# A change to a kernel

A Trainium2 kernel in raw Bass. Each change is traced through the code before it is run; then its result is given, and at the end why.

## The kernel

This version passes the check below. Parts that the changes do not touch are left out, as marked.

~~~python
from contextlib import ExitStack
import numpy as np
import concourse.bass as bass
from concourse import mybir
F32 = mybir.dt.float32
BF16 = mybir.dt.bfloat16
I32 = mybir.dt.int32
U32 = mybir.dt.uint32
ALU = mybir.AluOpType
ACT = mybir.ActivationFunctionType
AX = mybir.AxisListType
P = 128
EPS = 1e-5
MASKED = -1e30
ROUND = 1.5 * 2.0 ** 23
def decoder_layer(nc, x, ids, ctx_t, qkv_t, wo, gamma_beta, gate_t, w13_t, w2_lo_t, w2_hi_t, out):
    T, D = x.shape
    KD = D // P
    NT = T // P
    B = ids.shape[0]
    TB = NT // B
    S = T // B
    E2 = ctx_t.shape[2]
    VOCAB = 12500
    PER_EXPERT = VOCAB // E2
    E3 = gate_t.shape[2]
    TOPK = 2
    F3 = w13_t.shape[3] // 2
    F3R = F3 - P
    HALVES = 2
    BH = B // HALVES
    NT2H = T // P // HALVES + E2 - 1
    NT2 = HALVES * NT2H
    NT3 = TOPK * T // P + E3 - 1
    LOOP = 8
    FIRST = 6
    assert KD == 2 and TB == 2 and D == 256 and P < F3 <= 2 * P
    with ExitStack() as stack:
        def sb(name, shape, dt=F32):
            return stack.enter_context(nc.sbuf_tensor(name, shape, dt))
        def sem(name):
            return stack.enter_context(nc.semaphore(name))
        h2_dram = [nc.dram_tensor(f"h2_rows{h}", [T // HALVES, D], F32).ap() for h in range(HALVES)]
        y2_dram = nc.dram_tensor("y2_rows", [T + NT2 * P, D], F32).ap()
        h3_dram = nc.dram_tensor("h3_rows", [T, D], F32).ap()
        y3_dram = nc.dram_tensor("y3_rows", [TOPK * T + NT3 * P, D], F32).ap()
        bank = [stack.enter_context(nc.psum_tensor(f"bank{i}", [P, 512], F32)) for i in range(8)]
        ident = sb("ident", [P, P])
        ident_bf = sb("ident_bf", [P, P], BF16)
        causal_bf = sb("causal_bf", [P, S], BF16)
# ... lines 51 to 54 left out
        iota_part = sb("iota_part", [P, 1])
        iota_col = sb("iota_col", [P, TOPK * NT])
        pow_half = sb("pow_half", [P, TB])
        qkv_sb = sb("qkv_sb", [P, 3, KD, D])
        wo_sb = sb("wo_sb", [P, KD, D])
        gb_sb = sb("gb_sb", [P, 2, KD])
        qk_sb = sb("qk_sb", [P, KD, D])
        vo_sb = sb("vo_sb", [P, KD, D])
        ctx_sb = sb("ctx_sb", [P, KD, E2, D])
        gate_sb = sb("gate_sb", [P, KD, E3])
        w13_sb = sb("w13_sb", [P, KD, E3, 2 * F3])
        w2a_sb = sb("w2a_sb", [P, E3, D])
        w2b_sb = sb("w2b_sb", [F3R, E3, D])
        x_sb = sb("x_sb", [P, NT, D])
        h1_sb = sb("h1_sb", [P, NT, D])
        xn_sb = sb("xn_sb", [P, NT, D])
        xh_sb = sb("xh_sb", [P, NT, D])
        x1_sb = sb("x1_sb", [P, NT, D])
        h2_sb = xn_sb
        x2_sb = x_sb
        h3_sb = h1_sb
        y2_sb = xh_sb
        y3_sb = sb("y3_sb", [P, TOPK, NT, D])
        out_sb = x1_sb
        NORMS = 4
        stats = sb("stats", [P, NORMS, NT, 6])
        meanvar = sb("meanvar", [P, NORMS, NT, 2])
        vareps = sb("vareps", [P, NORMS, NT])
        rstd = sb("rstd", [P, NORMS, NT])
        shift = sb("shift", [P, B])
        xnT_sb = sb("xnT_sb", [P, 2, KD, S])
        pT_sb = sb("pT_sb", [P, 2, KD, S])
        vv_sb = sb("vv_sb", [P, 2, TB, D])
        prob_sb = sb("prob_sb", [P, 2, TB, S])
        probT_sb = sb("probT_sb", [P, 2, 3, P])
        negmax = sb("negmax", [P, NT])
        rowsum = sb("rowsum", [P, NT])
        rowinv = sb("rowinv", [P, NT])
        class Routing:
            def __init__(self, tag, E, C, tiles):
# ... lines 95 to 115 left out
                self.dest = sb(f"{tag}_dest", [P, tiles], I32)
                self.src = sb(f"{tag}_src", [P, tiles], I32)
                self.past = sb(f"{tag}_past", [P, tiles, E])
                self.tile_f = sb(f"{tag}_tile_f", [P, tiles])
# ... lines 120 to 132 left out
        ntile_offset = sb("ntile_offset", [P, HALVES * E2])
        R3 = Routing("r3", E3, TOPK * NT, NT3)
        R2.psum, R2.psum_table = bank[7], bank[7][:, 64:64 + 3 * NT2]
        R2.rows, R3.rows = T // HALVES, T
        R3.psum, R3.psum_table = bank[4], bank[5][:, 0:3 * NT3]
        ids_sb = sb("ids_sb", [NT, P], I32)
        ids_f = sb("ids_f", [NT, P])
        top_val = sb("top_val", [P, NT, 8])
        top_idx = sb("top_idx", [P, NT, 8], U32)
        gap = sb("gap", [P, NT])
        top_w = sb("top_w", [P, TOPK, NT])
        h3T_sb = sb("h3T_sb", [P, 2, KD, P])
        rows_in = sb("rows_in", [P, 4, D])
        rowsT = sb("rowsT", [P, 2, KD, P])
        silu_sb = sb("silu_sb", [P, 2, D])
        prod_sb = sb("prod_sb", [P, 2, D])
        prodT = sb("prodT", [P, 2, 2, P])
        rows_out = sb("rows_out", [P, 4, D])
        s_ids = sem("s_ids")
        s_x = [sem(f"s_x_in{b}") for b in range(B)]
        s_wattn = sem("s_wattn")
        s_wv = sem("s_wv")
        s_wo = sem("s_wo")
        s_gb = sem("s_gb")
        s_ctx = sem("s_ctx")
        s_gate = sem("s_gate")
        s_w13 = sem("s_w13")
        s_w2a = sem("s_w2a")
        s_w2b = sem("s_w2b")
        s_fill = sem("s_fill")
        s_ident = sem("s_ident")
        s_const = sem("s_const")
        s_qk = sem("s_qk")
        s_vo = sem("s_vo")
        s_qk_sb = sem("s_qk_sb")
        s_vo_sb = sem("s_vo_sb")
        s_stat = [sem(f"s_stat{n}") for n in range(NORMS)]
        s_mv = [sem(f"s_mv{n}") for n in range(NORMS)]
        s_var = [sem(f"s_var{n}") for n in range(NORMS)]
        s_rstd = [sem(f"s_rstd{n}") for n in range(NORMS)]
        s_norm = [sem(f"s_norm{n}") for n in range(NORMS)]
        s_xh = sem("s_xh")
# ... lines 175 to 206 left out
        s_out = sem("s_out")
        class ExpertBlock:
            def __init__(self, tag, routing, first_w, first_n, width, second_w, src, dst):
                self.routing, self.tiles = routing, routing.tiles
                self.first_w, self.first_n, self.width = first_w, first_n, width
                self.second_w, self.src, self.dst = second_w, src, dst
                self.s_in = [sem(f"{tag}_in{m}") for m in range(4)]
                self.s_rowsT = sem(f"{tag}_rowsT")
                self.s_rowsT_sb = sem(f"{tag}_rowsT_sb")
                self.s_first = sem(f"{tag}_first")
                self.s_silu = sem(f"{tag}_silu")
                self.s_prod = sem(f"{tag}_prod")
                self.s_prodT = sem(f"{tag}_prodT")
                self.s_prodT_sb = sem(f"{tag}_prodT_sb")
                self.s_rest_sb = sem(f"{tag}_rest_sb")
                self.s_second = sem(f"{tag}_second")
                self.s_y = sem(f"{tag}_y")
                self.s_done = [sem(f"{tag}_done{m}") for m in range(4)]
            def scattered(self, eng, tiles):
                for m in range(4):
                    eng.wait_ge(self.s_done[m], 16 * len(range(m, tiles, 4)))
        X2 = ExpertBlock("x2", R2, ctx_sb, D, D, [ctx_sb[:, k] for k in range(KD)], h2_dram, y2_dram)
        X3 = ExpertBlock("x3", R3, w13_sb, 2 * F3, F3, [w2a_sb, w2b_sb], [h3_dram], y3_dram)
        def pipeline(eng, tiles, step, turn=lambda: None):
            def at(i):
                step(i, i % 4, i // 4, i)
            turns = (tiles - 1 - FIRST) // LOOP
            if turns < 2:
                turns = 0
            for i in range(FIRST):
                at(i)
            if turns:
                with nc.Fori(0, turns, engines=(eng.engine,), hint_back_edge=True) as n:
                    turn()
                    for u in range(FIRST, FIRST + LOOP):
                        step(n * LOOP + u, u % 4, n * (LOOP // 4) + u // 4, None)
            turn()
            for i in range(FIRST + LOOP * turns, tiles + 2):
                at(i)
        block = stack.enter_context(nc.Block())
        @block.sync
        def _(sp):
            rows = x.rearrange("(c p) d -> p c d", p=P)
            for b in range(B):
                sp.dma_start(x_sb[:, b * TB:(b + 1) * TB, :], rows[:, b * TB:(b + 1) * TB, :]).then_inc(s_x[b], 16)
            sp.dma_start(ctx_sb[:, :, :, :], ctx_t).then_inc(s_ctx, 16)
            sp.dma_start(gate_sb[:, :, :], gate_t).then_inc(s_gate, 16)
            sp.dma_start(w13_sb[:, :, :, :], w13_t).then_inc(s_w13, 16)
            sp.dma_start(w2a_sb[:, :, :], w2_lo_t).then_inc(s_w2a, 16)
            sp.dma_start(w2b_sb[:, :, :], w2_hi_t).then_inc(s_w2b, 16)
            h3_rows = h3_dram.rearrange("(c p) d -> p c d", p=P)
            for b in range(B):
                sp.wait_ge(s_norm[2], TB * (b + 1))
                h2_rows = h2_dram[b // BH].rearrange("(c p) d -> p c d", p=P)
                sp.dma_start(h2_rows[:, b % BH * TB:(b % BH + 1) * TB, :], h2_sb[:, b * TB:(b + 1) * TB, :]).then_inc(s_h2_out[b], 16)
            y2_rows = y2_dram[0:T, :].rearrange("(c p) d -> p c d", p=P)
            for b in range(B):
                if b % BH == 0:
                    X2.scattered(sp, NT2H * (b // BH + 1))
                sp.dma_start(y2_sb[:, b * TB:(b + 1) * TB, :], y2_rows[:, b * TB:(b + 1) * TB, :]).then_inc(s_y2_in[b], 16)
            for b in range(B):
                sp.wait_ge(s_norm[3], b + 1)
                sp.wait_ge(s_norm3_act, b + 1)
                sp.dma_start(h3_rows[:, b * TB:(b + 1) * TB, :], h3_sb[:, b * TB:(b + 1) * TB, :]).then_inc(s_h3_out, 16)
            X3.scattered(sp, NT3)
            y3_rows = y3_dram[0:TOPK * T, :].rearrange("(k c p) d -> p k c d", k=TOPK, p=P)
            for b in range(B):
                for k in range(TOPK):
                    sp.dma_start(y3_sb[:, k, b * TB:(b + 1) * TB, :], y3_rows[:, k, b * TB:(b + 1) * TB, :]).then_inc(s_y3_in[b], 16)
            out_rows = out.rearrange("(c p) d -> p c d", p=P)
            for b in range(B):
                sp.wait_ge(s_sum, TB * (b + 1))
                sp.dma_start(out_rows[:, b * TB:(b + 1) * TB, :], out_sb[:, b * TB:(b + 1) * TB, :]).then_inc(s_out, 16)
            sp.wait_ge(s_out, 16 * B)
        @block.gpsimd
        def _(pool):
            pool.memset(ident[:, :], 0.0).then_inc(s_fill, 1)
            pool.memset(pow_half[:, :], -0.5).then_inc(s_fill, 1)
            pool.wait_ge(s_fill, 1)
            pool.affine_select(out=ident[:, :], in_=ident[:, :], compare_op=ALU.not_equal, fill=1.0, base=0,
                               pattern=[[-1, P]], channel_multiplier=1).then_inc(s_ident, 1)
            pool.memset(causal_bf[:, :], 0.0).then_inc(s_fill, 1)
            pool.memset(before_bf[:, :], 1.0).then_inc(s_fill, 1)
            pool.memset(ones_bf[:, :], 1.0).then_inc(s_fill, 1)
            pool.wait_ge(s_ident, 1)
            pool.tensor_copy(ident_bf[:, :], ident[:, :]).then_inc(s_const, 1)
            pool.wait_ge(s_fill, 5)
            pool.affine_select(out=causal_bf[:, :], in_=causal_bf[:, :], compare_op=ALU.is_ge, fill=MASKED, base=S - P,
                               pattern=[[-1, S]], channel_multiplier=1).then_inc(s_const, 1)
            pool.affine_select(out=before_bf[:, :], in_=before_bf[:, :], compare_op=ALU.is_gt, fill=0.0, base=0,
                               pattern=[[1, P]], channel_multiplier=-1).then_inc(s_const, 1)
            pool.iota(iota_slot[:, :], pattern=[[1, P]], base=0, channel_multiplier=0,
                      allow_small_or_imprecise_dtypes=True).then_inc(s_const, 1)
            pool.iota(iota_part[:, :], pattern=[[0, 1]], base=0, channel_multiplier=1,
                      allow_small_or_imprecise_dtypes=True).then_inc(s_const, 1)
            pool.iota(iota_col[:, :], pattern=[[1, TOPK * NT]], base=0, channel_multiplier=0,
                      allow_small_or_imprecise_dtypes=True).then_inc(s_const, 1)
            pool.iota(iota_bf[:, :], pattern=[[1, P]], base=0, channel_multiplier=0,
                      allow_small_or_imprecise_dtypes=True).then_inc(s_const, 1)
            for R in (R2, R3):
                pool.iota(R.spare[:, :], pattern=[[P, R.tiles]], base=R.C * P, channel_multiplier=1,
                          allow_small_or_imprecise_dtypes=True).then_inc(s_const, 1)
            def inverse_root(n, b):
                pool.wait_ge(s_var[n], b + 1)
                pool.tensor_tensor(rstd[:, n, b * TB:(b + 1) * TB], vareps[:, n, b * TB:(b + 1) * TB], pow_half[:, :],
                                   ALU.pow).then_inc(s_rstd[n], 1)
            def residual(b):
                pool.wait_ge(s_norm[0], TB * (b + 1))
                pool.tensor_tensor(xh_sb[:, b * TB:(b + 1) * TB, :], x_sb[:, b * TB:(b + 1) * TB, :],
                                   h1_sb[:, b * TB:(b + 1) * TB, :], ALU.add).then_inc(s_xh, 1)
            def half_ready(j):
                if j % NT2H == 0:
                    for b in range(BH):
                        pool.wait_ge(s_h2_out[j // NT2H * BH + b], 16)
            def route_by_slot(blk, start, ready=None, between=lambda j: None):
                def gather(j):
                    if ready is not None:
                        ready(j)
                    if j >= 4:
                        pool.wait_ge(blk.s_rowsT, j - 3)
                    pool.indirect_dma_start(
                        out=rows_in[:, j % 4, :], out_offset=None, in_=blk.src[j * len(blk.src) // blk.tiles],
                        in_offset=bass.IndirectOffsetOnAxis(ap=blk.routing.src[:, j:j + 1].bitcast(U32), axis=0),
                    ).then_inc(blk.s_in[j % 4], 16)
                def scatter(j):
                    pool.wait_ge(blk.s_y, j + 1)
                    pool.indirect_dma_start(
                        out=blk.dst, in_=rows_out[:, j % 4, :], in_offset=None,
                        out_offset=bass.IndirectOffsetOnAxis(ap=blk.routing.dest[:, j:j + 1].bitcast(U32), axis=0),
                    ).then_inc(blk.s_done[j % 4], 16)
                if start:
                    for j in range(4):
                        gather(j)
                    return
                LAG = 3
                for j in range(blk.tiles + LAG):
                    if j + 4 < blk.tiles:
                        gather(j + 4)
                    if j >= LAG:
                        scatter(j - LAG)
                    between(j - LAG)
# ... lines 348 to 356 left out
            for b in range(B):
                if b >= 1:
                    inverse_root(2, b - 1)
                if b + 3 < B:
                    inverse_root(0, b + 3)
                    inverse_root(1, b + 3)
                    residual(b + 3)
            pool.wait_ge(R2.s_ready, 1)
            route_by_slot(X2, True, half_ready)
            inverse_root(2, B - 1)
            def first_half_roots(j):
                if NT2 - 3 <= j < NT2 - 3 + BH:
                    inverse_root(3, j - (NT2 - 3))
            route_by_slot(X2, False, half_ready, first_half_roots)
            for b in range(BH, B):
                inverse_root(3, b)
            pool.wait_ge(s_h3_out, 16 * B)
            pool.wait_ge(R3.s_ready, 1)
            route_by_slot(X3, True)
            route_by_slot(X3, False)
        @block.vector
        def _(dve):
            for R in (R2, R3):
                dve.memset(R.carry[:, :], 1.0).then_inc(R.s_init, 1)
                dve.memset(R.goes_on[:, :, :], 1.0).then_inc(R.s_init, 1)
            dve.memset(half_first[:, :], 0.0).then_inc(R2.s_init, 1)
            dve.memset(half_offset[:, :], 0.0).then_inc(R2.s_init, 1)
            dve.memset(half_counted[:, :], 0.0).then_inc(R2.s_init, 1)
            dve.memset(half_last[:, :], float(E2 - 1)).then_inc(R2.s_init, 1)
            for R in (R2, R3):
                dve.wait_ge(R.s_init, 2)
                dve.memset(R.goes_on[:, :, 0:1], 0.0).then_inc(R.s_init, 1)
# ... lines 389 to 393 left out
            dve.memset(half_last[:, NT2H:NT2], float(2 * E2 - 1)).then_inc(R2.s_init, 1)
            def moments(n, src, b):
                ts = range(b * TB, (b + 1) * TB)
                for t in ts:
                    dve.bn_stats(stats[:, n, t, :], src[:, t, :]).then_inc(s_stat[n], 1)
                for t in ts:
                    dve.wait_ge(s_stat[n], t + 1)
                    dve.bn_aggr(meanvar[:, n, t, :], stats[:, n, t, :]).then_inc(s_mv[n], 1)
                dve.wait_ge(s_mv[n], TB * (b + 1))
                dve.tensor_scalar(vareps[:, n, b * TB:(b + 1) * TB], meanvar[:, n, b * TB:(b + 1) * TB, 1], EPS, None,
                                  ALU.add).then_inc(s_var[n], 1)
            def normalise(n, dst, src, b):
                dve.wait_ge(s_rstd[n], b + 1)
                for t in range(b * TB, (b + 1) * TB):
                    dve.tensor_scalar(dst[:, t, :], src[:, t, :], meanvar[:, n, t, 0:1], rstd[:, n, t:t + 1],
                                      ALU.subtract, ALU.mult).then_inc(s_norm[n], 1)
            def norm_a(b):
                dve.wait_ge(s_x[b], 16)
                moments(0, x_sb, b)
            def norm_b(b):
                normalise(0, h1_sb, x_sb, b)
                dve.wait_ge(s_norm[0], TB * (b + 1))
                moments(1, h1_sb, b)
            def norm_c(b):
                normalise(1, xn_sb, h1_sb, b)
            def row_max(b):
                for i in range(TB):
                    t = b * TB + i
                    dve.wait_ge(s_score, t + 1)
                    dve.tensor_reduce(negmax[:, t:t + 1], bank[3 + i][:, 0:(i + 1) * P], AX.X, ALU.max,
                                      negate=True).then_inc(s_max, 1)
            def prob_transposed(b):
                dve.wait_ge(s_probT, b + 1)
                if b >= 2:
                    dve.wait_ge(s_attn, b - 1)
                dve.tensor_copy(probT_sb[:, b % 2, :, :], bank[5][:, 0:3 * P]).then_inc(s_probT_sb, 1)
                dve.wait_ge(s_exp, TB * (b + 1))
                dve.reciprocal(rowinv[:, b * TB:(b + 1) * TB], rowsum[:, b * TB:(b + 1) * TB]).then_inc(s_inv, 1)
            def attention_out(b):
                dve.wait_ge(s_attn, b + 1)
                dve.wait_ge(s_inv, b + 1)
                dve.wait_ge(s_xh, b + 1)
                for i in range(TB):
                    t = b * TB + i
                    dve.scalar_tensor_tensor(out=x1_sb[:, t, :], in0=bank[6][:, i * D:(i + 1) * D],
                                             scalar=rowinv[:, t:t + 1], in1=xh_sb[:, t, :], op0=ALU.mult,
                                             op1=ALU.add).then_inc(s_x1, 1)
                dve.wait_ge(s_x1, TB * (b + 1))
                moments(2, x1_sb, b)
            def token_experts():
                dve.wait_ge(s_idsT, 1)
                dve.wait_ge(R2.s_init, 12)
                for e in range(1, E2):
                    if e > 1:
                        dve.wait_ge(R2.s_step, e - 1)
                    dve.scalar_tensor_tensor(out=R2.expert[:, :], in0=bank[7][:, 0:NT], scalar=float(e * PER_EXPERT),
                                             in1=half_first[:, :] if e == 1 else R2.expert[:, :],
                                             op0=ALU.is_ge, op1=ALU.add).then_inc(R2.s_step, 1)
                dve.wait_ge(R2.s_step, E2 - 1)
            class Steps:
                def __init__(self, R, done):
                    self.R, self.n = R, done
                def step(self, ins):
                    self.n += 1
                    ins.then_inc(self.R.s_step, 1)
                def join(self):
                    dve.wait_ge(self.R.s_step, self.n)
            def slot_onehot(R):
                E, C = R.E, R.C
                dve.tensor_tensor(R.onehot[:, :, :], iota_slot[:, 0:E].rearrange("p (e o) -> p e o", o=1).to_broadcast([P, E, C]),
                                  R.expert[:, :].rearrange("p (o c) -> p o c", o=1).to_broadcast([P, E, C]),
                                  ALU.is_equal).then_inc(R.s_onehot, 1)
            def slot_ranks(R, done):
                own = Steps(R, done)
                step, join = own.step, own.join
                E, C, NTL = R.E, R.C, R.tiles
# ... lines 470 to 510 left out
            def slot_rows(R, done):
                own = Steps(R, done)
                step, join = own.step, own.join
                C, NTL = R.C, R.tiles
# ... lines 515 to 517 left out
                step(dve.tensor_tensor(R.at_tile[:, :, 2, :],
                                       iota_slot[:, 0:NTL].rearrange("p (o j) -> p o j", o=1).to_broadcast([P, C, NTL]),
                                       R.tile_of[:, :].rearrange("p (c o) -> p c o", o=1).to_broadcast([P, C, NTL]),
                                       ALU.is_equal))
                step(dve.scalar_tensor_tensor(out=R.row_of[:, :], in0=R.tile_of[:, :], scalar=float(-P), in1=R.slot[:, :],
# ... lines 523 to 525 left out
                step(dve.tensor_tensor(R.at_tile[:, :, 1, :], R.at_tile[:, :, 2, :],
                                       iota_col[:, 0:C].rearrange("p (c o) -> p c o", o=1).to_broadcast([P, C, NTL]),
                                       ALU.mult))
                for c in range(C):
# ... lines 530 to 532 left out
            def slot_tables(R, done):
# ... lines 534 to 544 left out
                join()
                dve.tensor_scalar(R.src[:, :], R.dest[:, :], R.rows - 1, None, ALU.bitwise_and).then_inc(R.s_ready, 1)
            def expert_vector(blk, after=lambda i: None):
                factor0 = blk.first_n - blk.width
                def step(i, m, q, known):
                    def rows_transposed(j, mj):
                        dve.wait_ge(blk.s_rowsT, j + 1)
                        if known is None or known >= 1:
                            dve.wait_ge(blk.s_first, j - 1)
                        dve.tensor_copy(rowsT[:, mj % 2, :, :], bank[mj % 2][:, 0:D]).then_inc(blk.s_rowsT_sb, 1)
                    if known == 0:
                        dve.wait_ge(blk.s_rowsT, 1)
                        dve.tensor_copy(rowsT[:, 0, :, :], bank[0][:, 0:D]).then_inc(blk.s_rowsT_sb, 1)
                    if known is None or known + 1 < blk.tiles:
                        rows_transposed(i + 1, m + 1)
                    if blk is X3 and (known is None or 2 <= known):
                        dve.wait_ge(blk.s_prodT, i - 1)
                        if known is None or known >= 4:
                            dve.wait_ge(blk.s_second, i - 3)
                        dve.tensor_copy(prodT[0:F3R, m % 2, 1, :], bank[m % 2][0:F3R, D:D + P]).then_inc(blk.s_rest_sb, 1)
                    if known is None or known < blk.tiles:
                        dve.wait_ge(blk.s_silu, i + 1)
                        if known is None or known >= 2:
                            dve.wait_ge(blk.s_prodT, i - 1)
                        dve.tensor_tensor(prod_sb[:, m % 2, 0:blk.width], silu_sb[:, m % 2, 0:blk.width],
                                          bank[2 + m % 2][:, factor0:factor0 + blk.width], ALU.mult).then_inc(blk.s_prod, 1)
                    after(known)
                pipeline(dve, blk.tiles, step)
            norm_a(0)
            norm_a(1)
            norm_b(0)
            dve.wait_ge(s_ids, 16)
            dve.tensor_copy(ids_f[:, :], ids_sb[:, :]).then_inc(s_idsf, 1)
            norm_a(2)
            norm_b(1)
            norm_c(0)
            token_experts()
            dve.wait_ge(s_const, 9)
            slot_onehot(R2)
# ... lines 584 to 604 left out
            def second_residual(b):
                dve.wait_ge(s_y2_in[b], 16)
                dve.tensor_tensor(x2_sb[:, b * TB:(b + 1) * TB, :], x1_sb[:, b * TB:(b + 1) * TB, :],
                                  y2_sb[:, b * TB:(b + 1) * TB, :], ALU.add).then_inc(s_x2, 1)
                dve.wait_ge(s_x2, b + 1)
                moments(3, x2_sb, b)
            def second_norm(b):
                t = b * TB
                dve.wait_ge(s_rstd[3], b + 1)
                dve.scalar_tensor_tensor(out=shift[:, b:b + 1], in0=meanvar[:, 3, t + 1, 0:1], scalar=-1.0,
                                         in1=rstd[:, 3, t + 1:t + 2], op0=ALU.mult, op1=ALU.mult).then_inc(s_shift, 1)
                dve.tensor_scalar(h3_sb[:, t, :], x2_sb[:, t, :], meanvar[:, 3, t, 0:1], rstd[:, 3, t:t + 1],
                                  ALU.subtract, ALU.mult).then_inc(s_norm[3], 1)
            def best_two(t):
                dve.wait_ge(s_logit, t + 1)
                lg = bank[2 + t % 2][:, 0:E3]
                dve.max(top_val[:, t, :], lg).then_inc(s_max8, 1)
                dve.wait_ge(s_max8, t + 1)
                dve.max_index(top_idx[:, t, :], top_val[:, t, :], lg).then_inc(s_idx8, 1)
            def first_half(i):
                n = i - (NT2 - 2)
                if 0 <= n < BH:
                    second_residual(n)
                if BH <= n < 2 * BH:
                    second_norm(n - BH)
# ... lines 630 to 638 left out
            dve.wait_ge(s_idx8, NT)
            dve.tensor_copy(R3.expert[:, :].rearrange("p (k t) -> p t k", k=TOPK), top_idx[:, :, 0:TOPK]).then_inc(R3.s_step, 1)
            dve.tensor_tensor(gap[:, :], top_val[:, :, 0], top_val[:, :, 1], ALU.subtract).then_inc(s_gap, 1)
            dve.wait_ge(R3.s_init, 3)
            dve.wait_ge(R3.s_step, 1)
            slot_onehot(R3)
            slot_tables(R3, slot_rows(R3, slot_ranks(R3, 1)))
# ... lines 646 to 659 left out
        def _(act):
# ... lines 661 to 665 left out
            act.wait_ge(s_qk, 1)
            act.activation(qk_sb[:, :, :], bank[3][:, :], ACT.Copy).then_inc(s_qk_sb, 1)
            def xn_transposed(b):
                act.wait_ge(s_xnT, b + 1)
                if b == 0:
                    act.wait_ge(s_gb, 16)
                if b >= 2:
                    act.wait_ge(s_score, TB * (b - 1))
                for k in range(KD):
                    act.activation(xnT_sb[:, b % 2, k, :], bank[0][:, k * S:(k + 1) * S], ACT.Identity,
                                   bias=gb_sb[:, 1, k:k + 1], scale=gb_sb[:, 0, k:k + 1]).then_inc(s_xnT_sb, 1)
            def projected_keys(b):
                act.wait_ge(s_pT, b + 1)
                if b >= 2:
                    act.wait_ge(s_score, TB * (b - 1))
                act.activation(pT_sb[:, b % 2, :, :], bank[1][:, :], ACT.Copy, scale=float(D) ** -0.5).then_inc(s_pT_sb, 1)
            def projected_values(b):
                act.wait_ge(s_vv, b + 1)
                if b >= 2:
                    act.wait_ge(s_attn, b - 1)
                act.activation(vv_sb[:, b % 2, :, :], bank[2][:, :], ACT.Copy).then_inc(s_vv_sb, 1)
            def exponentials(b):
                for i in range(TB):
                    t = b * TB + i
                    act.wait_ge(s_max, t + 1)
                    if b >= 2 and i == 0:
                        act.wait_ge(s_probT, b - 1)
                    act.activation(prob_sb[:, b % 2, i, 0:(i + 1) * P], bank[3 + i][:, 0:(i + 1) * P],
                                   ACT.Exp, bias=negmax[:, t:t + 1], accum_out=rowsum[:, t:t + 1]).then_inc(s_exp, 1)
            xn_transposed(0)
            act.wait_ge(s_vo, 1)
            act.activation(vo_sb[:, :, :], bank[4][:, :], ACT.Copy).then_inc(s_vo_sb, 1)
            projected_keys(0)
            xn_transposed(1)
# ... lines 700 to 707 left out
            def expert_scalar(blk):
                def step(i, m, q, known):
                    if known is None or known >= 2:
                        act.wait_ge(blk.s_prodT, i - 1)
                        if known is None or known >= 4:
                            act.wait_ge(blk.s_second, i - 3)
                        n = D if blk is X2 else P
                        act.activation(prodT[:, m % 2, 0:n // P, :], bank[4 + m % 2][:, 0:n], ACT.Copy).then_inc(blk.s_prodT_sb, 1)
                    if known is None or known < blk.tiles:
                        act.wait_ge(blk.s_first, i + 1)
                        if known is None or known >= 2:
                            act.wait_ge(blk.s_prod, i - 1)
                        act.activation(silu_sb[:, m % 2, 0:blk.width], bank[2 + m % 2][:, 0:blk.width], ACT.Silu).then_inc(blk.s_silu, 1)
                    if known is None or known >= 2:
                        act.wait_ge(blk.s_second, i - 1)
                        if known is None or known >= 6:
                            act.wait_ge(blk.s_done[(m + 2) % 4], (q - (1 if m < 2 else 0)) * 16)
                        act.activation(rows_out[:, (m + 2) % 4, :], bank[6 + m % 2][:, 0:D], ACT.Copy).then_inc(blk.s_y, 1)
                pipeline(act, blk.tiles, step)
            expert_scalar(X2)
            for t in range(NT):
                if t % TB == 0:
                    b = t // TB
                    act.wait_ge(s_shift, b + 1)
                    act.activation(h3_sb[:, t + 1, :], x2_sb[:, t + 1, :], ACT.Identity, bias=shift[:, b:b + 1],
                                   scale=rstd[:, 3, t + 1:t + 2]).then_inc(s_norm3_act, 1)
                act.wait_ge(s_h3T, t + 1)
                if t >= 2:
                    act.wait_ge(s_logit, t - 1)
                act.activation(h3T_sb[:, t % 2, :, :], bank[t % 2][:, 0:D], ACT.Copy).then_inc(s_h3T_sb, 1)
            act.wait_ge(s_gap, 1)
            for k in range(TOPK):
                act.activation(top_w[:, k, :], gap[:, :], ACT.Sigmoid, scale=1.0 - 2.0 * k).then_inc(s_topw, 1)
            expert_scalar(X3)
        @block.tensor
        def _(pe):
            def product(dst, lhs, rhs, signal=None):
                for k, (a, c) in enumerate(zip(lhs, rhs)):
                    ins = pe.matmul(dst, a, c, start=(k == 0), stop=(k == len(lhs) - 1))
                if signal is not None:
                    ins.then_inc(signal, 1)
            def cols(a, k):
                return a[:, k * P:(k + 1) * P]
            pe.wait_ge(s_wattn, 16)
            for i in range(KD):
                product(bank[3][:, i * D:(i + 1) * D], [cols(qkv_sb[:, 0, k, :], i) for k in range(KD)],
                        [qkv_sb[:, 1, k, :] for k in range(KD)], s_qk if i == KD - 1 else None)
            def value_output_weights():
                pe.wait_ge(s_wv, 16)
                pe.wait_ge(s_wo, 16)
                for i in range(KD):
                    product(bank[4][:, i * D:(i + 1) * D], [cols(qkv_sb[:, 2, k, :], i) for k in range(KD)],
                            [wo_sb[:, k, :] for k in range(KD)], s_vo if i == KD - 1 else None)
            def transpose_xn(b):
                pe.wait_ge(s_norm[1], TB * (b + 1))
                if b == 0:
                    pe.wait_ge(s_ident, 1)
                else:
                    pe.wait_ge(s_xnT_sb, KD * b)
                for k in range(KD):
                    for i in range(TB):
                        ins = pe.transpose(bank[0][:, k * S + i * P:k * S + (i + 1) * P], cols(xn_sb[:, b * TB + i, :], k), ident[:, :])
                ins.then_inc(s_xnT, 1)
            def project_keys(b):
                xT = xnT_sb[:, b % 2]
                pe.wait_ge(s_xnT_sb, KD * (b + 1))
                if b == 0:
                    pe.wait_ge(s_qk_sb, 1)
                else:
                    pe.wait_ge(s_pT_sb, b)
                for j in range(KD):
                    product(bank[1][:, j * S:(j + 1) * S], [cols(qk_sb[:, k, :], j) for k in range(KD)],
                            [xT[:, k, :] for k in range(KD)], s_pT if j == KD - 1 else None)
            def project_values(b):
                xT = xnT_sb[:, b % 2]
                if b == 0:
                    pe.wait_ge(s_vo_sb, 1)
                else:
                    pe.wait_ge(s_vv_sb, b)
                for i in range(TB):
                    product(bank[2][:, i * D:(i + 1) * D], [cols(xT[:, k, :], i) for k in range(KD)],
                            [vo_sb[:, k, :] for k in range(KD)], s_vv if i == TB - 1 else None)
# ... lines 790 to 804 left out
            def transpose_probs(b):
                pe.wait_ge(s_exp, TB * (b + 1))
                if b >= 1:
                    pe.wait_ge(s_probT_sb, b)
                for n, (i, j) in enumerate(((0, 0), (1, 0), (1, 1))):
                    ins = pe.transpose(bank[5][:, n * P:(n + 1) * P], cols(prob_sb[:, b % 2, i, :], j), ident[:, :])
                ins.then_inc(s_probT, 1)
            def attend(b):
                pe.wait_ge(s_probT_sb, b + 1)
                pe.wait_ge(s_vv_sb, b + 1)
                if b >= 1:
                    pe.wait_ge(s_x1, TB * b)
                vv, pT = vv_sb[:, b % 2], probT_sb[:, b % 2]
                product(bank[6][:, 0:D], [pT[:, 0, :]], [vv[:, 0, :]])
                product(bank[6][:, D:2 * D], [pT[:, 1, :], pT[:, 2, :]], [vv[:, 0, :], vv[:, 1, :]], s_attn)
            def slot_counts(R):
                pe.wait_ge(R.s_onehot, 1)
                flat = R.onehot[:, :, :].rearrange("p e c -> p (e c)")
                pe.matmul(R.psum[:, 0:R.E * R.C], before_bf[:, :], flat, start=True, stop=True)
                pe.matmul(R.psum[:, 256:256 + R.E * R.C], ones_bf[:, :], flat, start=True, stop=True).then_inc(R.s_counts, 1)
            def slot_table(R):
                for c in range(R.C):
                    pe.wait_ge(R.s_rows, c + 1)
                    ins = pe.matmul(R.psum_table, R.at_row[:, c, :], R.at_tile[:, c, :, :].rearrange("p a j -> p (a j)"),
                                    start=(c == 0), stop=(c == R.C - 1))
                ins.then_inc(R.s_table, 1)
            def expert_tensor(blk):
                experts = blk.routing.tile_expert
                loaded = {}
                def load_expert(j):
                    return pe.value_load(experts[0:1, bass.ds(j, 1)], min_val=0, max_val=blk.first_w.shape[2] - 1)
                def rows_transpose(j, m, q, known):
                    pe.wait_ge(blk.s_in[m % 4], q * 16)
                    if known is None or known >= 2:
                        pe.wait_ge(blk.s_rowsT_sb, j - 1)
                    if blk is X3 and (known is None or known >= 4):
                        pe.wait_ge(blk.s_rest_sb, j - 3)
                    for k in range(KD):
                        ins = pe.transpose(bank[m % 2][:, k * P:(k + 1) * P], cols(rows_in[:, m % 4, :], k), ident[:, :])
                    ins.then_inc(blk.s_rowsT, 1)
                def step(i, m, q, known):
                    if known is None or known < blk.tiles:
                        loaded[2] = load_expert(i)
                    if 0 not in loaded and (known is None or known >= 2):
                        loaded[0] = load_expert(i - 2)
                    if known == 0:
                        rows_transpose(0, 0, 1, 0)
                    if known is None or known >= 2:
                        pe.wait_ge(blk.s_prod, i - 1)
                        if known is None or known >= 4:
                            pe.wait_ge(blk.s_prodT_sb, i - 3)
                            if blk is X3:
                                pe.wait_ge(blk.s_rest_sb, i - 3)
                        src, dst = prod_sb[:, m % 2], bank[4 + m % 2]
                        pe.transpose(dst[:, 0:P], src[:, 0:P], ident[:, :])
                        if blk is X2:
                            rest = dst[:, P:2 * P]
                        else:
                            rest = bank[m % 2][0:blk.width - P, D:D + P]
                            if known is None or known < blk.tiles:
                                pe.wait_ge(blk.s_rowsT_sb, i + 1)
                        pe.transpose(rest, src[:, P:blk.width], ident[:, :]).then_inc(blk.s_prodT, 1)
                    if known is None or known + 1 < blk.tiles:
                        rows_transpose(i + 1, (m + 1) % 4, q + (2 if m == 3 else 1), None if known is None else known + 1)
                    if known is None or known < blk.tiles:
                        e = loaded[2]
                        pe.wait_ge(blk.s_rowsT_sb, i + 1)
                        if known is None or known >= 2:
                            pe.wait_ge(blk.s_prod, i - 1)
                        product(bank[2 + m % 2][:, 0:blk.first_n], [rowsT[:, m % 2, k, :] for k in range(KD)],
                                [blk.first_w[:, k, bass.ds(e, 1), :] for k in range(KD)], blk.s_first)
                    if known is None or known >= 2:
                        e = loaded[0]
                        pe.wait_ge(blk.s_prodT_sb, i - 1)
                        if blk is X3:
                            pe.wait_ge(blk.s_rest_sb, i - 1)
                        if known is None or known >= 4:
                            pe.wait_ge(blk.s_y, i - 3)
                        rest = blk.width - P
                        product(bank[6 + m % 2][:, 0:D], [prodT[:, m % 2, 0, :], prodT[0:rest, m % 2, 1, :]],
                                [blk.second_w[0][:, bass.ds(e, 1), :], blk.second_w[1][:, bass.ds(e, 1), :]], blk.s_second)
                    fresh = {k - 1: v for k, v in loaded.items() if k > 0}
                    loaded.clear()
                    loaded.update(fresh)
                def turn():
                    loaded.clear()
                pipeline(pe, blk.tiles, step, turn)
            transpose_xn(0)
            pe.wait_ge(s_idsf, 1)
            pe.transpose(bank[7][:, 0:NT], ids_f[:, :], ident[0:NT, 0:NT]).then_inc(s_idsT, 1)
            value_output_weights()
            project_keys(0)
            transpose_xn(1)
# ... lines 898 to 916 left out
            def gate(t):
                if t == 0:
                    pe.wait_ge(s_gate, 16)
                pe.wait_ge(s_h3T_sb, t + 1)
                if t >= 2:
                    pe.wait_ge(s_idx8, t - 1)
                product(bank[2 + t % 2][:, 0:E3], [h3T_sb[:, t % 2, k, :] for k in range(KD)],
                        [gate_sb[:, k, :] for k in range(KD)], s_logit)
            for t in range(NT):
                pe.wait_ge(s_norm[3] if t % TB == 0 else s_norm3_act, t // TB + 1)
                if t >= 2:
                    pe.wait_ge(s_h3T_sb, t - 1)
                for k in range(KD):
                    ins = pe.transpose(bank[t % 2][:, k * P:(k + 1) * P], cols(h3_sb[:, t, :], k), ident[:, :])
                ins.then_inc(s_h3T, 1)
                if t % (NT // 2) > 0:
                    gate(t - 1)
                if (t + 1) % (NT // 2) == 0:
                    gate(t)
            slot_counts(R3)
            slot_table(R3)
            for s in (s_w13, s_w2a, s_w2b):
                pe.wait_ge(s, 16)
            pe.wait_ge(R3.s_ready, 1)
            expert_tensor(X3)
def build(nc, args):
    decoder_layer(nc, *args)
def kernel(**inputs):
    import concourse.bacc as _bacc
    from concourse import mybir as _mybir
    from concourse.bass_utils import run_bass_kernel_spmd as _run
    a = {k: np.asarray(v) for k, v in inputs.items()}
    x = a["x"]
    T, D = x.shape[0] * x.shape[1], x.shape[2]
    KD = D // P
    ctx, qkv, wo = a["ctx_2048"], a["L0_attn_qkv"], a["L0_attn_o_proj"]
    w1, w2, w3, gate = a["L0_ffn_w1"], a["L0_ffn_w2"], a["L0_ffn_w3"], a["L0_ffn_gate_w"]
    E2, E3 = ctx.shape[0], gate.shape[0]
    laid = {
        "x": x.reshape(T, D),
# ... lines 957 to 960 left out
        "gamma_beta": np.stack([a["L0_attn_gamma"], a["L0_attn_beta"]]).reshape(2, KD, P).transpose(2, 0, 1),
        "gate_t": gate.reshape(E3, KD, P).transpose(2, 1, 0),
        "w13_t": np.concatenate([w1, w3], axis=1).reshape(E3, -1, KD, P).transpose(3, 2, 0, 1),
        "w2_lo_t": w2[:, :, 0:P].transpose(2, 0, 1),
        "w2_hi_t": w2[:, :, P:].transpose(2, 0, 1),
    }
    nc = _bacc.Bacc("TRN2", target_bir_lowering=False, num_devices=1)
    arrays, args = {}, []
    for name, v in laid.items():
        v = np.ascontiguousarray(v)
        arrays[f"in_{name}"] = v
        args.append(nc.dram_tensor(f"in_{name}", v.shape, _mybir.dt.from_np(v.dtype), kind="ExternalInput").ap())
    args.append(nc.dram_tensor("out_rows", [T, D], _mybir.dt.float32, kind="ExternalOutput").ap())
# ... lines 974 to 977 left out
~~~

## The check

Each version is built for the chip and then run in the instruction-level simulator with its race detector on. The run must end, and the outputs must be finite and agree with the reference within bounds. A version can fail by a data race, a semaphore race, a deadlock, NaN or inf, wrong values, a read of memory that it has not written, or a refusal by the build. The simulator fills memory that was never written with NaN and refuses most reads of bytes that still belong to an earlier tile.

## Change 1, to the kernel above

~~~diff
--- before.py
+++ after.py
@@ -3,6 +3,7 @@
 import concourse.bass as bass
 from concourse import mybir
 F32 = mybir.dt.float32
+F32R = mybir.dt.float32r
 BF16 = mybir.dt.bfloat16
 I32 = mybir.dt.int32
 U32 = mybir.dt.uint32
@@ -64,7 +65,7 @@
         gate_sb = sb("gate_sb", [P, KD, E3])
         w13_sb = sb("w13_sb", [P, KD, E3, 2 * F3])
         w2a_sb = sb("w2a_sb", [P, E3, D])
-        w2b_sb = sb("w2b_sb", [F3R, E3, D])
+        w2r_sb = sb("w2r_sb", [P, E3, D], F32R)
         x_sb = sb("x_sb", [P, NT, D])
         h1_sb = sb("h1_sb", [P, NT, D])
         xn_sb = sb("xn_sb", [P, NT, D])
@@ -75,6 +76,7 @@
         h3_sb = h1_sb
         y2_sb = xh_sb
         y3_sb = sb("y3_sb", [P, TOPK, NT, D])
+        w2_rest = y3_sb[:, :, :, :].rearrange("p k t d -> p (k t) d")[:, 0:E3, :]
         out_sb = x1_sb
         NORMS = 4
         stats = sb("stats", [P, NORMS, NT, 6])
@@ -147,6 +149,8 @@
         silu_sb = sb("silu_sb", [P, 2, D])
         prod_sb = sb("prod_sb", [P, 2, D])
         prodT = sb("prodT", [P, 2, 2, P])
+        rest_sb = sb("rest_sb", [P, 2, 4, F3R], F32R)
+        restT = sb("restT", [P, 2, P], F32R)
         rows_out = sb("rows_out", [P, 4, D])
         s_ids = sem("s_ids")
         s_x = [sem(f"s_x_in{b}") for b in range(B)]
@@ -158,7 +162,9 @@
         s_gate = sem("s_gate")
         s_w13 = sem("s_w13")
         s_w2a = sem("s_w2a")
-        s_w2b = sem("s_w2b")
+        s_w2_rest = sem("s_w2_rest")
+        s_w2_high = sem("s_w2_high")
+        s_w2_low = sem("s_w2_low")
         s_fill = sem("s_fill")
         s_ident = sem("s_ident")
         s_const = sem("s_const")
@@ -216,6 +222,8 @@
                 self.s_first = sem(f"{tag}_first")
                 self.s_silu = sem(f"{tag}_silu")
                 self.s_prod = sem(f"{tag}_prod")
+                self.s_high = sem(f"{tag}_high")
+                self.s_low = sem(f"{tag}_low")
                 self.s_prodT = sem(f"{tag}_prodT")
                 self.s_prodT_sb = sem(f"{tag}_prodT_sb")
                 self.s_rest_sb = sem(f"{tag}_rest_sb")
@@ -226,7 +234,7 @@
                 for m in range(4):
                     eng.wait_ge(self.s_done[m], 16 * len(range(m, tiles, 4)))
         X2 = ExpertBlock("x2", R2, ctx_sb, D, D, [ctx_sb[:, k] for k in range(KD)], h2_dram, y2_dram)
-        X3 = ExpertBlock("x3", R3, w13_sb, 2 * F3, F3, [w2a_sb, w2b_sb], [h3_dram], y3_dram)
+        X3 = ExpertBlock("x3", R3, w13_sb, 2 * F3, F3, [w2a_sb], [h3_dram], y3_dram)
         def pipeline(eng, tiles, step, turn=lambda: None):
             def at(i):
                 step(i, i % 4, i // 4, i)
@@ -253,7 +261,8 @@
             sp.dma_start(gate_sb[:, :, :], gate_t).then_inc(s_gate, 16)
             sp.dma_start(w13_sb[:, :, :, :], w13_t).then_inc(s_w13, 16)
             sp.dma_start(w2a_sb[:, :, :], w2_lo_t).then_inc(s_w2a, 16)
-            sp.dma_start(w2b_sb[:, :, :], w2_hi_t).then_inc(s_w2b, 16)
+            for g in range(4):
+                sp.dma_start(w2_rest[g * F3R:(g + 1) * F3R, :, :], w2_hi_t).then_inc(s_w2_rest, 16)
             h3_rows = h3_dram.rearrange("(c p) d -> p c d", p=P)
             for b in range(B):
                 sp.wait_ge(s_norm[2], TB * (b + 1))
@@ -370,6 +379,11 @@
             route_by_slot(X2, False, half_ready, first_half_roots)
             for b in range(BH, B):
                 inverse_root(3, b)
+            pool.wait_ge(s_w2_high, 1)
+            pool.wait_ge(s_rstd[3], B)
+            low = slice(2 * F3R, P)
+            pool.tensor_tensor(w2r_sb[low, :, :], w2_rest[low, :, :], w2r_sb[low, :, :].bitcast(F32),
+                               ALU.subtract).then_inc(s_w2_low, 1)
             pool.wait_ge(s_h3_out, 16 * B)
             pool.wait_ge(R3.s_ready, 1)
             route_by_slot(X3, True)
@@ -561,13 +575,22 @@
                         dve.wait_ge(blk.s_prodT, i - 1)
                         if known is None or known >= 4:
                             dve.wait_ge(blk.s_second, i - 3)
-                        dve.tensor_copy(prodT[0:F3R, m % 2, 1, :], bank[m % 2][0:F3R, D:D + P]).then_inc(blk.s_rest_sb, 1)
+                        dve.tensor_copy(restT[:, m % 2, :], bank[m % 2][:, D:D + P]).then_inc(blk.s_rest_sb, 1)
                     if known is None or known < blk.tiles:
                         dve.wait_ge(blk.s_silu, i + 1)
                         if known is None or known >= 2:
                             dve.wait_ge(blk.s_prodT, i - 1)
                         dve.tensor_tensor(prod_sb[:, m % 2, 0:blk.width], silu_sb[:, m % 2, 0:blk.width],
                                           bank[2 + m % 2][:, factor0:factor0 + blk.width], ALU.mult).then_inc(blk.s_prod, 1)
+                        if blk is X3:
+                            last = prod_sb[:, m % 2, P:F3].rearrange("p (o f) -> p o f", o=1).to_broadcast([P, 2, F3R])
+                            halves = rest_sb[:, m % 2, :, :].rearrange("p (r h) f -> p r h f", h=2)
+                            high, low = halves[:, :, 0, :], halves[:, :, 1, :]
+                            dve.wait_ge(blk.s_prod, i + 1)
+                            dve.tensor_copy(high, last).then_inc(blk.s_high, 1)
+                            dve.wait_ge(blk.s_high, i + 1)
+                            dve.tensor_tensor(low, last, high.bitcast(F32),
+                                              ALU.subtract).then_inc(blk.s_low, 1)
                     after(known)
                 pipeline(dve, blk.tiles, step)
             norm_a(0)
@@ -725,6 +748,8 @@
                         act.activation(rows_out[:, (m + 2) % 4, :], bank[6 + m % 2][:, 0:D], ACT.Copy).then_inc(blk.s_y, 1)
                 pipeline(act, blk.tiles, step)
             expert_scalar(X2)
+            act.wait_ge(s_w2_rest, 16 * 4)
+            act.activation(w2r_sb[:, :, :], w2_rest, ACT.Copy).then_inc(s_w2_high, 1)
             for t in range(NT):
                 if t % TB == 0:
                     b = t // TB
@@ -850,7 +875,7 @@
                     if known == 0:
                         rows_transpose(0, 0, 1, 0)
                     if known is None or known >= 2:
-                        pe.wait_ge(blk.s_prod, i - 1)
+                        pe.wait_ge(blk.s_low if blk is X3 else blk.s_prod, i - 1)
                         if known is None or known >= 4:
                             pe.wait_ge(blk.s_prodT_sb, i - 3)
                             if blk is X3:
@@ -858,12 +883,13 @@
                         src, dst = prod_sb[:, m % 2], bank[4 + m % 2]
                         pe.transpose(dst[:, 0:P], src[:, 0:P], ident[:, :])
                         if blk is X2:
-                            rest = dst[:, P:2 * P]
+                            rest, last = dst[:, P:2 * P], src[:, P:D]
                         else:
-                            rest = bank[m % 2][0:blk.width - P, D:D + P]
+                            rest = bank[m % 2][:, D:D + P]
+                            last = rest_sb[:, m % 2, :, :].rearrange("p g f -> p (g f)").bitcast(F32)
                             if known is None or known < blk.tiles:
                                 pe.wait_ge(blk.s_rowsT_sb, i + 1)
-                        pe.transpose(rest, src[:, P:blk.width], ident[:, :]).then_inc(blk.s_prodT, 1)
+                        pe.transpose(rest, last, ident[:, :]).then_inc(blk.s_prodT, 1)
                     if known is None or known + 1 < blk.tiles:
                         rows_transpose(i + 1, (m + 1) % 4, q + (2 if m == 3 else 1), None if known is None else known + 1)
                     if known is None or known < blk.tiles:
@@ -880,9 +906,12 @@
                             pe.wait_ge(blk.s_rest_sb, i - 1)
                         if known is None or known >= 4:
                             pe.wait_ge(blk.s_y, i - 3)
-                        rest = blk.width - P
-                        product(bank[6 + m % 2][:, 0:D], [prodT[:, m % 2, 0, :], prodT[0:rest, m % 2, 1, :]],
-                                [blk.second_w[0][:, bass.ds(e, 1), :], blk.second_w[1][:, bass.ds(e, 1), :]], blk.s_second)
+                        lhs = [prodT[:, m % 2, k, :] for k in range(len(blk.second_w))]
+                        rhs = [w[:, bass.ds(e, 1), :] for w in blk.second_w]
+                        if blk is X3:
+                            lhs.append(restT[:, m % 2, :])
+                            rhs.append(w2r_sb[:, bass.ds(e, 1), :])
+                        product(bank[6 + m % 2][:, 0:D], lhs, rhs, blk.s_second)
                     fresh = {k - 1: v for k, v in loaded.items() if k > 0}
                     loaded.clear()
                     loaded.update(fresh)
@@ -935,8 +964,9 @@
                     gate(t)
             slot_counts(R3)
             slot_table(R3)
-            for s in (s_w13, s_w2a, s_w2b):
+            for s in (s_w13, s_w2a):
                 pe.wait_ge(s, 16)
+            pe.wait_ge(s_w2_low, 1)
             pe.wait_ge(R3.s_ready, 1)
             expert_tensor(X3)
 def build(nc, args):
~~~

### Trace

1. The hunks in order.
 - Name `F32R` is added.
 - `w2b_sb` `[F3R, E3, D]` becomes `w2r_sb` `[P, E3, D]` in F32R.
 - `w2_rest` is an fp32 view of `y3_sb`, first `E3` rows of `(k t)`.
 - New `rest_sb` `[P, 2, 4, F3R]` and `restT` `[P, 2, P]`, both F32R.
 - `s_w2b` is replaced by `s_w2_rest`, `s_w2_high`, `s_w2_low`; each block gains `s_high`, `s_low`.
 - `X3.second_w` shrinks to `[w2a_sb]`.
 - sync: four DMAs of `w2_hi_t` into `w2_rest`.
 - gpsimd: a subtract on partitions from `2 * F3R` of `w2r_sb`.
 - vector: the rest copy now covers 128 partitions into `restT`; a high copy and a low subtract are added.
 - scalar: a Copy of `w2_rest` into `w2r_sb` after X2.
 - tensor: transpose wait, operand and output widened; second product rebuilt; tail waits changed.

2. Sizes. The code fixes B: `between(j - LAG)` ends at j = tiles-1, so `first_half_roots` reaches n = 0, 1, 2 only, and `first_half` spans i = NT2-2..NT2+1, four values for `2 * BH`. That gives BH = 2, B = 4, NT = 8. Then `TOPK * NT` = 16. Slot counts place `E3 * 16` columns at offset 256 of a 512-column bank, so E3 <= 16. Does `[:, 0:E3, :]` fit in 16 rows? Yes, at either bound.

3. F3R is not printed as a number. The four-group layout fills 128 partitions only for F3R = 32 (F3 = 160). `restT` takes `bank[m % 2][:, D:D + P]`, and the transpose input has 4*F3R columns for a 128-partition output, so every new shape says 32. With it the DMAs write partitions 0-31, 32-63, 64-95, 96-127, and the Copy reads only written bytes. The input shapes are set outside the printed code, so a small doubt remains.

4. Space. `w2r_sb` costs the same E3*D*4 bytes of each partition that `w2b_sb` reserved. `rest_sb` adds 2*4*32*4 = 1024 bytes and `restT` 1024: growth 2 KiB. Six semaphores are added in net. Parts of both lists are left out, so neither total can be formed.

5. Arithmetic. Groups of `rest_sb`: g = 2r+h, so g0 and g2 are high, g1 and g3 low. `w2r_sb` rows 0-63 hold rounded w, rows 64-127 hold w minus rounded w. The contraction gives (high+low)*w_high + (high+low)*w_low, each group meeting its 32 weight rows. Does the pool read the rounded w in rows 64-127 before overwriting it? `in1` is `w2r_sb[low].bitcast(F32)`, written for all 128 partitions by the Copy and ordered by `pool.wait_ge(s_w2_high, 1)`. The values match the old product closely.

6. `w2_rest` lifetime. Writes: four DMAs, 64 increments; the reader waits `16 * 4`, the full total, so no partial count can meet it. Last writer of `y3_sb`: the `s_y3_in` DMAs, after `X3.scattered(sp, NT3)`. That needs `s_done`, then scatter, `s_y`, `s_second`, and PE passed `pe.wait_ge(s_w2_low, 1)` before X3. The pool read ends with `s_w2_low`, the scalar read with `s_w2_high`, which the pool waited for. Both reads precede the overwrite.

7. Start-up deadlock? ACT after X2 waits only for DMAs that SP issues before its first compute wait. Pool waits `s_w2_high` after X2's routing; ACT's X2 needs X2 scatters, all issued by then. `pool.wait_ge(s_rstd[3], B)`: the pool issued BH roots in `first_half_roots` and two in the following loop, 4 in all, fed by DVE moments. The last two moments need `s_y2_in`, which depends on X2 scatters, not on the new operation. No cycle.

8. Vector additions. At i = 0: `s_prod` 1, wait 1, high, `s_high` 1, wait 1, low, `s_low` 1. At i = 7: waits 8 and 8. In the rolled loop i is `n * LOOP + u`, so the counts follow. The Trainium skill says same-engine read-after-write needs a semaphore; both added waits supply it.
 Overwrite of `rest_sb[:, i%2]` at step i: its last reader is PE's transpose of tile i-2, which raises `s_prodT` to i-1, and `dve.wait_ge(blk.s_prodT, i - 1)` stands before the product. Closed.

9. PE side. At i = 2 it waits `s_low` >= 1, tile 0; at the last step i = tiles+1 it waits `tiles`, which DVE reaches at step tiles-1. Low follows the observed `s_prod`, so `prod_sb` and both halves are covered. PE writes bank i%2 columns 256-383 in four quadrants now, not one. Who else is in that bank? The rows copy for tile i: closed by `s_rowsT_sb` i+1, already reached for the final two steps. The rest copy of step i-2, count i-3: closed by `pe.wait_ge(blk.s_rest_sb, i - 3)`.

10. Next write into bank i%2 is `rows_transpose(i+2)` in step i+1, waiting `s_rest_sb` j-3 = i-1, exactly the copy of step i. For j = 4 it is 1, the copy at step 2. The wider read cannot overlap a PE write. Accumulation bits: this bank receives transposes only, so a cleared bit harms nothing.

11. `restT[:, i%2]` is written at step i; last reader is the second product of step i-2, count i-3, matched by `dve.wait_ge(blk.s_second, i - 3)`. The reader waits `s_rest_sb` i-1. `prodT[:, :, 1, :]` is no longer written in X3, but `range(len(blk.second_w))` is 1 there, so it is not read; X2 keeps two operands and `src[:, P:D]`.

12. Steady-state cycle? DVE step i reads rows i+1, needing PE's transposes of step i, which need `s_low` i-1 from DVE step i-2. PE's second product needs `s_rest_sb` i-1, issued before DVE's wait on `s_silu`. Nothing turns back.

13. Operand legality. The F32R product pairs `restT` with `w2r_sb`, both F32R, 256 columns, and both are produced by instructions with F32R outputs. It shares an fp32 PSUM group with the fp32 product of `prodT`; start only on k = 0. The transpose sees fp32 on both operands through `bitcast(F32)`. The pool touches SBUF only, starting at partition 64. DVE's two SBUF inputs start in quadrant 0. The broadcast input repeats a source, not a destination. No DMA touches F32R, so no cast arises. The Trainium skill does not say whether GpSimd may write float32r.

14. Weighing. No fault was met. The riskiest new access is the four-quadrant transpose into `bank[m % 2]`, closed by `pe.wait_ge(blk.s_rest_sb, i - 3)` together with `s_rowsT_sb` i+1. Residual doubt lies in builder rules for F32R and in unseen sizes. A pass is expected.

Verdict before the run: it passes the check (chance of passing: 82 in 100).

### Result

The version failed with a data race.

~~~text
RaceCondition: Serialization hazard (Pool instruction with Q7 core 0 reading SBUF partitions 64-79 then Pool instruction with Q7 core 4 reading SBUF partitions 64-79): the earlier instruction is Pool instruction #69 and engine Pool is only synchronized with Pool instructions through #68 when the current instruction issues; two Q7 cores both reading, or both writing, the same 16 SBUF partitions at the same time can corrupt data and hang the Pool engine (seen on trn2 hardware). Make the Pool engine wait for the earlier instruction's completion before it issues the current one.
Earlier instruction:
I-296 :  PL TensorTensor wait:S[s_rstd3]>=4 out=[dt.float32r@w2r_sb_set+196608:[[3072, 64], [1, 3072]]] in=[dt.float32@y3_sb_set+262144:[[4096, 64], [1, 3072]], dt.float32@w2r_sb_set+196608:[[3072, 64], [1, 3072]]] op=AluOpType.subtract  update:S[s_w2_low]++1
Current instruction:
I-301 :  PL DMACopy out=[dt.float32@rows_in_set:[[1024, 128], [1, 256]]] in=[dt.float32@h3_rows_set:[[256, 1024], [1, 256]], dt.uint32@r3_src_set:[[27, 128], [1, 1]], R[Pool_last_index_299]] queue=qPoolDynamic mode=Copy oob_is_err=True cce_op=AluOpType.bypass single_packet=False ant_dge_precooked=False  update:S[x3_in0]+=16
~~~

## Trying a fix

The earlier instruction is Pool #69, the new `pool.tensor_tensor` on `low = slice(2 * F3R, P)`: 64 partitions from 64. The Q7 cores are counted from the operand's start partition, so core 0 reads 64-79. The current instruction is the first X3 gather into `rows_in`; it reads its offsets `r3_src` over 128 partitions, where core 4 owns 64-79. The waits between them, on `s_h3_out` and `R3.s_ready`, do not depend on `s_w2_low`, and program order is no barrier between cores, so Pool is known complete only through #68. On the entry side `pool.wait_ge(s_rstd[3], B)` already orders #68. The exit side needs a wait on the subtract's own increment, `s_w2_low` 1, before `route_by_slot(X3, True)`. All other printed Pool compute operands start at partition 0.

~~~diff
--- before.py
+++ after.py
@@ -385,4 +385,5 @@
             pool.tensor_tensor(w2r_sb[low, :, :], w2_rest[low, :, :], w2r_sb[low, :, :].bitcast(F32),
                                ALU.subtract).then_inc(s_w2_low, 1)
+            pool.wait_ge(s_w2_low, 1)
             pool.wait_ge(s_h3_out, 16 * B)
             pool.wait_ge(R3.s_ready, 1)
~~~

The added wait makes Pool observe the completion of its subtract before any X3 gather issues, so cores 0 and 4 cannot both be reading partitions 64-79. `s_w2_low` gets exactly one increment, from an instruction ahead of the wait, so no deadlock or count error arises. PE's wait on the same semaphore is unaffected. What remains is a fault that the run had not reached, in the X3 float32r product or its buffers; the trace's steps 8 to 11 hold on the counts. Chance of passing: 88 in 100.

The patched version passed the check.

The run confirms that Pool's own wait on `s_w2_low` removes the report and that no further fault shows in this check; the patched version was not run on a chip. The patch cures the fault: no gather issues before the subtract completes. It gives up only the overlap of the subtract with the first X3 gather. Some lines behind `R3.s_ready` are left out, but the message settles the point: at the gather Pool was synchronized only through #68, so neither wait had brought it the subtract's completion. The same wait placed directly before `route_by_slot(X3, True)` would serve as well.

## Why change 1 failed

The deciding rule, that two Q7 cores must not both read, or both write, the same 16 partitions at once, comes from the message. The Trainium skill's GPSIMD page adds that consecutive Pool instructions are no barrier between the cores. Before the change, the last Pool compute instruction was an `inverse_root(3, b)`, whose completion reached Pool through `s_rstd[3]`, `s_norm[3]` and `s_h3_out`. A chip is exposed too, since the hazard is real on trn2.

The trace in hindsight. No step checked the subtract against the next Pool instruction. Step 13 came closest: "The pool touches SBUF only, starting at partition 64", and treated the start as legality only. Step 6 used `s_w2_low` to protect `y3_sb`, and step 7 tested the waits only for a cycle; that Pool itself had seen the subtract finish was left unchecked. Listing Pool's waits between the subtract and `route_by_slot(X3, True)`, and asking of each what feeds it, would have shown the gap that the patched version closes.

Step 14's "No fault was met" is therefore false, and the riskiest new access was the subtract, not the transpose that it names. Step 9, which the try counts among the steps that hold, is wrong on one count: in the final two steps `s_rowsT_sb` never reaches i+1, since it ends at `tiles`. The access is still safe, because there is no rows copy of tile i there and PE waited for `tiles` in step tiles-1. Step 10's "this bank receives transposes only" holds within X3 but not throughout the kernel, since `project_keys` forms products in `bank[1]` earlier. Step 2 reached a true value by an incomplete argument: its loop ranges only bound BH from above and leave BH = 1 open, which the printed `norm_a(2)` excludes, since it needs B > 2. The 1024 rows in the message give NT = 8 and, with TB = 2, B = 4, confirming the value.

To carry over. When a change adds or moves a Pool instruction, or drops a wait around one, map the Q7 cores of its compute operands from their start partitions. Compare them with every other Pool instruction that may be in flight with it, indirect DMAs and their offset reads included. Where different cores both read, or both write, the same 16 partitions, look for a Pool wait that the first instruction's completion feeds, since another engine's wait does not hold Pool.
